# A change to a kernel

A Trainium2 kernel in raw Bass. Each change is traced through the code before it is run; then its result is given, and at the end why.

## The inputs

From the reference program:

~~~python
kernel_name = 'mk_gnn_preln_d2_gnn_r8_997d68'
~~~

The reference program's inputs, by name, type and shape:

~~~text
x: float32 [6250, 128]
src: int32 [100000]
dst: int32 [100000]
edge_attr_128: float32 [100000, 128]
L0_gnn_W1: float32 [2, 128, 128]
L0_gnn_b1: float32 [2, 128]
L0_gnn_gamma: float32 [2, 128]
L0_gnn_beta: float32 [2, 128]
L0_gnn_W2: float32 [2, 128, 128]
L0_gnn_b2: float32 [2, 128]
L1_gnn_w1a: float32 [128, 128]
L1_gnn_b1a: float32 [128]
L1_gnn_w1b: float32 [128, 128]
L1_gnn_b1b: float32 [128]
L1_gnn_eps1: float32 []
L1_gnn_w2a: float32 [128, 128]
L1_gnn_b2a: float32 [128]
L1_gnn_w2b: float32 [128, 128]
L1_gnn_b2b: float32 [128]
L1_gnn_eps2: float32 []
~~~

## The kernel

This version passes the check below. Parts that the changes do not touch are left out, as marked.

~~~python
from contextlib import ExitStack
from itertools import accumulate, groupby
from math import sqrt
import concourse.bass as bass
from concourse import mybir
ALU = mybir.AluOpType
ACT = mybir.ActivationFunctionType
AX_X = mybir.AxisListType.X
F32 = mybir.dt.float32
I32 = mybir.dt.int32
I16 = mybir.dt.int16
F16 = mybir.dt.float16
BF16 = mybir.dt.bfloat16
P = 128
NODES = 6250
EDGES = 100000
D = 128
EPP = 4
SUP = P * EPP
SUPERS = -(-EDGES // SUP)
TAIL_START = EDGES - SUP
OVERLAP = SUPERS * SUP - EDGES
SLOTS = 4
TURNS = SUPERS // SLOTS
HALVES = (range(0, 2), range(2, SLOTS))
WINDOWS = len(HALVES)
# ... lines 27 to 29 left out
PADDED = BLOCKS * P
# ... lines 31 to 33 left out
FIRST = P
SECOND = SUPERS - FIRST
LAST_BLOCK = NODES - (BLOCKS - 1) * P
# ... lines 37 to 56 stand in the diff
UNIT_SIZES = unit_sizes()
# ... lines 58 to 63 stand in the diff
    UNIT_RUNS.append((same[0], len(same), UNIT_END[same[0]] - n, n))
KEPT_TURNS = TURNS - SKIP
LEFT_PAIRS = KEPT_TURNS // 2
UPG = 12
KEPT = (LEFT_PAIRS + 1) * UPG
RING = 3
CELL_RING = 6
EDGE_TURNS = 2 * TURNS
RAW_TURNS = 2
ROW_SLOT = 2
ROW_TURNS = (25, TURNS - 1)
# ... lines 75 to 82 stand in the diff
    c0, c1 = LAYER_CHUNKS[layer], LAYER_CHUNKS[layer + 1]
    at = [c0 + (c1 - c0) * min(max(t - RAW_TURNS, 0), COUNT_TURNS) // COUNT_TURNS for t in (k, k + 1)]
    return range(at[0], at[1])
def slot_chunks(n, u):
# ... lines 87 to 100 stand in the diff
LN_EPS = 1e-5
BN_EPS = 1e-5
LAYERS = 4
# ... lines 104 to 110 stand in the diff
def group_cols(g):
    return g * GB * P, len(group_blocks(g)) * P
def real_cols(g):
    c0, n = group_cols(g)
    return min(n, NODES - c0)
def gnn_kernel(nc, x, src, dst, edge_attr, W1, b1, gamma, beta, W2, b2,
               w1a, b1a, w1b, b1b, eps1, w2a, b2a, w2b, b2b, eps2, out):
    with ExitStack() as ctx:
        ctx.enter_context(nc.allow_non_contiguous_dma(reason="columns of biases"))
        def sb(name, shape, dt=F32):
            return ctx.enter_context(nc.sbuf_tensor(name, shape, dt))
        def sem(name):
            return ctx.enter_context(nc.semaphore(name))
        count_store = nc.dram_tensor("count_store", [KEPT, P, CB], F16, kind="Internal").ap()
        table = nc.dram_tensor("node_table", [PADDED, D], F32, kind="Internal").ap()
        ident = sb("ident", [P, P])
# ... lines 127 to 132 stand in the diff
        bias_second = sb("bias_second", [P, LAYERS])
        bn_gamma = sb("bn_gamma", [P, 2])
        bn_beta = sb("bn_beta", [P, 2])
        bias_last = sb("bias_last", [P, D])
# ... lines 137 to 139 left out
        hid = sb("hid", [P, PADDED])
        raw = hid[:, 0:4 * SUP].bitcast(I32).rearrange("p (t e) -> p t e", t=4)
# ... lines 142 to 148 stand in the diff
        raw_neg_mean = hid[:, RAW0 + 9 * RAW_CHUNKS:RAW0 + 10 * RAW_CHUNKS]
        raw_var = hid[:, RAW0 + 10 * RAW_CHUNKS:RAW0 + 11 * RAW_CHUNKS]
        raw_rstd = hid[:, RAW0 + 11 * RAW_CHUNKS:RAW0 + 12 * RAW_CHUNKS]
        chunk_stat = sb("chunk_stat", [P, 2, 2 * EPP])
        win_stat = sb("win_stat", [P, 2, 3])
        src_all = sb("src_all", [P, SUPERS + SLOTS, EPP], I32)
        loc_all = sb("loc_all", [P, SUPERS, EPP])
# ... lines 156 to 171 stand in the diff
        rows_h = sb("rows_h", [P, BLOCKS, D])
        acc = sb("acc", [P, ACC])
        hid_rows = hid[:, :].rearrange("p (b d) -> p b d", d=D)
# ... lines 175 to 192 left out
        cells = cell_room[:, 0:CELL_RING * CB].rearrange("p (r c) -> p r c", c=CB)
        counts = [cell_room[:, 0:UPG * HALF_B * CW].rearrange("p (s c) -> p s c", s=UPG),
                  hid[:, :].bitcast(F16)[:, 0:UPG * (BLOCKS - HALF_B) * CW].rearrange("p (s c) -> p s c", s=UPG)]
        row_slot = sb("row_slot", [P, EPP * D])
        product = row_slot[:, 0:UPG * CW].rearrange("p (s c) -> p s c", s=UPG)
        count_out = sb("count_out", [P, 2, CB], F16)
# ... lines 199 to 206 stand in the diff
            "p (t u j d) -> p t u j d", t=RING, u=SLOTS, j=EPP)
        psG = ctx.enter_context(nc.psum_tensor("psG", [P, 4, 512], F32))
        psA = ctx.enter_context(nc.psum_tensor("psA", [P, 4, 512], F32))
        iota_bank = psG[:, 2, :].bitcast(I16)
# ... lines 211 to 228 left out
        unit_step = sem("unit_step")
        shift_ready = sem("shift_ready")
        flag_turned = sem("flag_turned")
        shift_turned = sem("shift_turned")
        flag_ready = sem("flag_ready")
        chunks_turned = sem("chunks_turned")
        cell_shift_ready = sem("cell_shift_ready")
        cell_shift_turned = sem("cell_shift_turned")
# ... lines 237 to 242 stand in the diff
        centred = sem("centred")
# ... lines 244 to 281 left out
        windows_opened = sem("windows_opened")
# ... lines 283 to 288 stand in the diff
        count_stored = [sem(f"count_stored{h}") for h in range(2)]
# ... lines 290 to 301 left out
        LAG = 2
        NSPLIT = len(SPLIT)
        CHUNK_ROWS = ((0, FIRST), (1, COUNTED - FIRST))
        STAT_COLS = ((0, 0, 0, 3, 2, 0), (1, 0, 3, 1, 0, 256), (2, 1, 0, 1, 1, 256), (3, 1, 1, 3, 3, 0))
        CHUNK_COLS = (((0, 0), (3, 400)), ((2, 0), (3, 432)))
# ... lines 307 to 309 left out
        def load_plan(eng):
            eng.wait_ge(plan_ready, 2)
# ... lines 312 to 326 left out
        def _(sp):
            def load_indices(arr, k, loaded):
                half = FIRST * SUP
                sp.dma_start(raw[:, k, :], arr[0:half].rearrange("(s e) -> s e", e=SUP)).then_inc(loaded, 16)
                sp.dma_start(raw[0:SECOND - 1, k + 1, :],
                             arr[half:half + (SECOND - 1) * SUP].rearrange("(s e) -> s e", e=SUP)).then_inc(loaded, 16)
                sp.dma_start(raw[SECOND - 1:SECOND, k + 1, :],
                             arr[TAIL_START:EDGES].rearrange("(s e) -> s e", s=1)).then_inc(loaded, 16)
            load_indices(src, 0, src_loaded)
            sp.wait_ge(pad_cleared, 1)
            for g in range(GROUPS):
# ... lines 338 to 341 left out
                else:
                    sp.dma_start(rows_x[0:LAST_BLOCK, b0, :], x[b0 * P:NODES, :]).then_inc(x_loaded[g], 16)
            load_indices(dst, 2, dst_loaded)
            for l in range(2):
                sp.dma_start(w_first[:, l, :], W1[l]).then_inc(params_loaded, 16)
                sp.dma_start(w_second[:, l, :], W2[l]).then_inc(params_loaded, 16)
# ... lines 348 to 369 left out
            def gather_rows(layer, t):
                for k, (first, used) in enumerate(zip(ROW_STARTS, ROW_TURNS)):
                    p0 = (t - first) * ROW_STEP
                    if not 0 <= p0 < P:
                        continue
                    if t == first:
                        sp.wait_ge(table_written, 16 * GROUPS * (layer + 1))
                        if layer or k:
                            last = (layer * TURNS + ROW_TURNS[k - 1] - (0 if k else TURNS)) * SLOTS + ROW_SLOT
                            sp.wait_ge(summed, last + 1)
# ... lines 380 to 387 left out
            def store_table(version):
                for g in range(GROUPS):
                    b0, nb = g * GB, len(group_blocks(g))
                    sp.wait_ge(rows_ready, version * LG + g + 1)
                    sp.dma_start(table_b[:, b0:b0 + nb, :], rows_h[:, b0:b0 + nb, :]).then_inc(table_written, 16)
            def edges(layer):
                for n in range(layer * TURNS, (layer + 1) * TURNS):
                    for k in units_in(turn_chunks(n)):
                        sp.wait_ge(count_evicted, k + 1)
                        sp.dma_start(count_store[k], count_out[:, k % 2, :]).then_inc(count_stored[k % 2], 16)
                    if n + RING < EDGE_TURNS:
                        sp.wait_ge(scattered[n % 2], sp.snap(rounds * (n // 2 + 1) + 1))
                        load_turn(n + RING)
                    gather_rows(layer, n % TURNS)
            def load_half(layer, k, h):
# ... lines 403 to 405 left out
                sp.wait_ge(counts_used[h], n)
# ... lines 407 to 409 left out
            def load_counts(layer):
                sp.wait_ge(parts_ready, (layer - 1) * NSPLIT)
# ... lines 412 to 419 left out
            rounds = load_rounds(sp)
            edges(0)
# ... lines 422 to 428 stand in the diff
            load_half(2, 0, 0)
# ... lines 430 to 434 left out
            for g in range(GROUPS):
                b0, nb = g * GB, len(group_blocks(g))
                sp.wait_ge(rows_ready, LAYERS * LG + g + 1)
# ... lines 438 to 440 left out
                else:
                    sp.dma_start(out[b0 * P:NODES, :], rows_h[0:LAST_BLOCK, b0, :]).then_inc(out_written, 16)
            sp.wait_ge(out_written, 16 * GROUPS)
        @block.gpsimd
        def _(pool):
# ... lines 446 to 448 left out
            nc.gpsimd.memset(ident[:, :], 0.0).then_inc(consts_made, 1)
            pool.wait_ge(consts_made, 3)
            nc.gpsimd.affine_select(out=ident[:, :], in_=ident[:, :], compare_op=ALU.not_equal, fill=1.0,
                                    base=0, pattern=[[-1, P]], channel_multiplier=1).then_inc(consts_made, 1)
            nc.gpsimd.iota(iota_c[:, :], pattern=[[1, IOTA]], base=0, channel_multiplier=0).then_inc(more_consts, 1)
# ... lines 454 to 459 stand in the diff
                    pool.wait_ge(table_written, 16 * GROUPS * 2)
                for n in range(layer * TURNS, (layer + 1) * TURNS):
                    if n == RAW_TURNS:
# ... lines 463 to 495 left out
        def _(act):
# ... lines 497 to 511 left out
            def centre_raw(n):
                act.wait_ge(raw_var_ready, n + 1)
                act.activation(raw_rstd, raw_var, ACT.Sqrt, bias=small_eps[:, 0:1]).then_inc(raw_std_ready, 1)
                for u in range(SLOTS):
                    for j in range(EPP):
                        c = u * EPP + j
                        last = act.activation(xg[:, n, u, j, :], xg[:, n, u, j, :], ACT.Relu, bias=raw_neg_mean[:, c:c + 1])
# ... lines 519 to 525 stand in the diff
                             ).then_inc(count_evicted, 1)
# ... lines 527 to 591 left out
            def hidden(layer, g):
                c0, w = group_cols(g)
                act.wait_ge(first_done, layer * LG + g + 1)
                bank = g % 4 if layer != 2 else g % 2
                act.activation(hid[:, c0:c0 + w], psG[:, bank, 0:w], ACT.Identity if layer < 2 else ACT.Relu,
                               bias=bias_first[:, layer:layer + 1]).then_inc(hid_ready, 1)
            def second_out(layer, g):
                c0, w = group_cols(g)
# ... lines 600 to 602 left out
            def rows_out(layer, g):
# ... lines 604 to 607 left out
                bank = g % 4 if layer != 2 else 2 + g % 2
                act.copy(rows_h[:, b0:b0 + nb, :], psG[:, bank, 0:nb * P].rearrange("p (b d) -> p b d", d=D)
                         ).then_inc(rows_ready, 1)
            def mlp(layer):
# ... lines 612 to 619 left out
                for g in range(GROUPS + behind):
                    if g < GROUPS and layer < 2:
                        c0, w = group_cols(g)
# ... lines 623 to 630 left out
            for g in range(GROUPS):
                c0, w = group_cols(g)
# ... lines 633 to 655 left out
        def _(dve):
            steps = [0]
            def link(ins):
                steps[0] += 1
                ins.then_inc(vec, 1)
                dve.wait_ge(vec, steps[0])
# ... lines 662 to 670 left out
            def norm_rows(q):
# ... lines 672 to 689 left out
                for g in range(GROUPS + LAG):
# ... lines 691 to 697 left out
                    if q == 1 and g >= LAG:
                        c0, w = group_cols(g - LAG)
# ... lines 700 to 702 left out
            def raw_statistics(n):
# ... lines 704 to 717 left out
                nc.vector.scalar_tensor_tensor(out=raw_var, in0=raw_tmp[:, 2, :], scalar=1.0 / D,
                                               in1=raw_var, op0=ALU.mult, op1=ALU.add).then_inc(raw_var_ready, 1)
# ... lines 720 to 750 left out
            def add_windows(layer, q, uses, adds):
# ... lines 752 to 754 left out
                for h, first in enumerate(firsts):
                    dve.wait_ge(window_added, dve.snap(adds + h + 1))
                    window_add(psG[:, q, h * WIN:(h + 1) * WIN], first, WIN).then_inc(window_added, 1)
# ... lines 758 to 761 left out
            def set_windows(n, r, rows, iota):
                q, super0 = n % 2, (n % TURNS) * SLOTS
                pair0 = super0 // 2
                nc.vector.tensor_scalar(first_i[:, q, :], pair_f[:, pair0:pair0 + WINDOWS],
                                        round_off[0:1, bass.DynSlice(r, 1)], float(NODES),
                                        ALU.add, ALU.min).then_inc(firsts_set[q], 1)
                loc = loc_all[:, super0:super0 + SLOTS, :].rearrange("p s j -> p (s j)")
                nc.vector.scalar_tensor_tensor(
# ... lines 770 to 773 left out
                    op0=ALU.subtract, op1=ALU.is_equal).then_inc(hot_set[q], 1)
            def chunk_rows(n):
                chunks = turn_chunks(n)
                if not chunks:
# ... lines 778 to 797 stand in the diff
                rows = xg[:, n % 2, u, :, :].rearrange("p j d -> p (j d)")
                if by_rows(n, u):
                    k, rows = ROW_TURNS.index(n % TURNS), row_slot[:, :]
                    dve.wait_ge(row_landed[k], 16 * SUP * (n // TURNS + 1))
                else:
# ... lines 803 to 815 stand in the diff
                            chunk_cells(c)
                        if n > RAW_TURNS:
# ... lines 818 to 820 left out
                            windows_of(layer, n, r, hot[:, n % 2, :, :, :])
# ... lines 822 to 827 stand in the diff
                with dve.Fori(0, rounds) as r:
# ... lines 829 to 834 left out
            def add_late_windows(q, uses, adds, firsts):
                dve.wait_ge(reduced[q], dve.snap(uses + 1))
                for h, first in enumerate(firsts):
                    dve.wait_ge(added, dve.snap(adds + (h + 1)))
                    window_add(psG[:, q, h * WIN:(h + 1) * WIN], first, WIN).then_inc(added, 1)
            def late_windows(layer, k, q):
# ... lines 841 to 844 left out
                with dve.Fori(0, rounds) as r:
                    uses = dve.snap(m + r)
                    add_late_windows(q, uses, dve.snap(r * WINDOWS + a), late_columns(q, uses))
                    nc.vector.tensor_scalar(first_i[:, q, :], pair_f[:, bass.DynSlice(pair0, WINDOWS)],
                                            round_off[0:1, bass.DynSlice(r, 1)], float(NODES),
                                            ALU.add, ALU.min).then_inc(firsts_ready[q], 1)
                    loc = loc_all[:, bass.DynSlice(super0, SLOTS), :].rearrange("p s j -> p (s j)")
                    nc.vector.scalar_tensor_tensor(
# ... lines 853 to 855 left out
                        op0=ALU.subtract, op1=ALU.is_equal).then_inc(hot_ready[q], 1)
            def add_units(layer, k, adds):
# ... lines 858 to 861 left out
                for w, first in enumerate(firsts):
                    dve.wait_ge(added, dve.snap(adds + (w + 1)))
                    window_add(product[:, w, :], first, CW).then_inc(added, 1)
            def counted_edges(layer):
# ... lines 866 to 876 left out
                end = dve.snap(pairs * pair_adds(rounds) + rounds * WINDOWS + before)
# ... lines 878 to 895 left out
            def mlp(layer):
                if layer < 2:
                    for g in range(GROUPS):
                        c0, _ = group_cols(g)
# ... lines 900 to 907 left out
                    nc.vector.tensor_tensor(bn_scale[:, :], bn_tmp[:, :], bn_gamma[:, layer:layer + 1], ALU.mult).then_inc(bn_step, 1)
                    dve.wait_ge(bn_step, 4 * layer + 3)
                    nc.vector.tensor_tensor(bn_tmp[:, :], bn_mv[:, 0:1], bn_scale[:, :], ALU.mult).then_inc(bn_step, 1)
                    dve.wait_ge(bn_step, 4 * layer + 4)
                    nc.vector.tensor_tensor(bn_shift[:, :], bn_beta[:, layer:layer + 1], bn_tmp[:, :], ALU.subtract).then_inc(bn_ready, 1)
# ... lines 913 to 933 left out
                else:
                    if layer == 2:
                        nc.vector.tensor_tensor(rows_x[:, :, :], rows_x[:, :, :],
                                                bias_last[:, :].unsqueeze(1).broadcast_to((P, BLOCKS, D)),
                                                ALU.add).then_inc(bias_added, 1)
                    behind = LAG + 1
                    for g in range(GROUPS + (behind if layer == 2 else 0)):
                        if g < GROUPS:
                            c0, w = group_cols(g)
                            dve.wait_ge(second_done, layer * LG + g + 1)
                            nc.vector.tensor_scalar(acc[:, c0:c0 + w], psA[:, g % 4, 0:w],
                                                    bias_second[:, layer:layer + 1], 0.0,
                                                    ALU.add, ALU.max).then_inc(next_ready, 1)
                        if layer == 2 and g >= behind:
                            c0, w = group_cols(g - behind)
                            dve.wait_ge(rows_turned, layer * LG + g - behind + 1)
                            nc.vector.tensor_scalar(acc[:, c0:c0 + w], acc[:, c0:c0 + w], one_eps[:, 1:2], None,
                                                    ALU.mult).then_inc(acc_scaled, 1)
# ... lines 952 to 958 left out
            for h, rows in halves:
# ... lines 960 to 971 stand in the diff
            for h, rows in halves:
# ... lines 973 to 982 left out
            link(nc.vector.tensor_tensor(pair_last_f[:, :], pair(last_f, 0, PAIRED), pair(last_f, 1, PAIRED), ALU.max))
            for k in range(2):
                nc.vector.tensor_tensor(pair(shift_f, k, PAIRED), pair(base_f, k, PAIRED), pair_f[:, :],
# ... lines 986 to 1028 stand in the diff
                nc.vector.tensor_copy(src_c[:, h * FIRST:h * FIRST + rows, :].rearrange("p s j -> p j s"),
                                      psG[:, bank, at:at + EPP * rows].rearrange("p (j s) -> p j s", j=EPP)).then_inc(src_cells, 1)
            dve.wait_ge(src_cells, 2)
            nc.vector.tensor_scalar(src_hi, src_c, P.bit_length() - 1, None, ALU.arith_shift_right).then_inc(src_cells, 1)
# ... lines 1033 to 1035 left out
            for h, rows in CHUNK_ROWS:
                bank, at = CHUNK_COLS[1][h]
                part = slice(h * FIRST, h * FIRST + rows)
                nc.vector.scalar_tensor_tensor(
# ... lines 1040 to 1042 left out
                    op0=ALU.mult, op1=ALU.add).then_inc(src_cells, 1)
            dve.wait_ge(src_cells, 6)
            dve.wait_ge(cell_shift_turned, 2)
            for bank in range(2):
                part = slice(bank * 512, min(CHUNKS, (bank + 1) * 512))
# ... lines 1048 to 1053 stand in the diff
            link(nc.vector.memset(loc_all[0:OVERLAP // EPP, SUPERS - 1, :], -1.0))
            dve.wait_ge(params_loaded, PARAMS)
            for k in range(2):
                link(nc.vector.tensor_scalar(one_eps[:, k:k + 1], eps_col[:, k:k + 1], 1.0, None, ALU.add))
            rounds = load_rounds(dve)
            for q in range(2):
# ... lines 1060 to 1066 stand in the diff
                    dve.wait_ge(consts_made, 4)
                elif layer == 1:
# ... lines 1069 to 1081 left out
        def _(pe):
# ... lines 1083 to 1097 left out
            def turn_rows(q):
                for g in range(GROUPS):
# ... lines 1100 to 1102 left out
                    for k, b in enumerate(group_blocks(g)):
                        last = nc.tensor.transpose(psG[:, g % 4, k * P:(k + 1) * P], rows_h[:, b, :], ident[:, :])
                    last.then_inc(cols_turned, 1)
# ... lines 1106 to 1124 stand in the diff
                with pe.Fori(0, rounds) as r:
                    pe.wait_ge(hot_set[q], pe.snap(rounds * (n // 2) + r + (spare_sets(layer, q) + 1)))
# ... lines 1127 to 1132 left out
                                    psG[:, q, h * WIN:(h + 1) * WIN], ea[:, t, u, j, :], rows[:, u, j, :],
                                    start=(u == slots[0] and j == 0), stop=(u == slots[-1] and j == EPP - 1))
# ... lines 1135 to 1140 stand in the diff
                out_cols = psA[:, 0, 0:UPG * CW].rearrange("p (s c) -> p s c", s=UPG)
                g = pe.snap(k + groups_before(layer, pairs) + 1)
# ... lines 1143 to 1175 left out
            def mlp(layer):
                if layer < 2:
                    pe.wait_ge(window_added, pe.snap(rounds * ((layer + 1) * TURNS * WINDOWS) + ((layer + 1) * 2 * WINDOWS + 1)))
                    pe.wait_ge(count_evicted, LAYER_UNITS[layer])
# ... lines 1180 to 1203 left out
            def first_product(layer, g, bank, banks):
                c0, w = group_cols(g)
# ... lines 1206 to 1209 left out
            def second_product(layer, g):
                c0, w = group_cols(g)
# ... lines 1212 to 1245 left out
            for h, rows in CHUNK_ROWS:
                for k, m, j, nj, bank, at in STAT_COLS:
                    for i in range(nj):
                        c0 = at + i * COUNTED + h * FIRST
                        col = m * EPP + j + i
# ... lines 1251 to 1257 stand in the diff
                             ).then_inc(shift_turned, 1)
            pe.wait_ge(loc_ready, 2)
            for k in range(2):
                for h, rows in CHUNK_ROWS:
                    bank, at = CHUNK_COLS[k][h]
                    for j in range(EPP):
                        last = nc.tensor.transpose(psG[:, bank, at + j * rows:at + (j + 1) * rows],
                                                   flt[0:rows, 2 * k + h, j * P:(j + 1) * P], ident[0:rows, 0:rows])
                last.then_inc(chunks_turned, 1)
# ... lines 1267 to 1276 stand in the diff
                if layer < 2:
# ... lines 1278 to 1303 left out
~~~

## The check

Each version is built for the chip and then run in the instruction-level simulator with its race detector on. The run must end, and the outputs must be finite and agree with the reference within bounds. A version can fail by a data race, a semaphore race, a deadlock, NaN or inf, wrong values, a read of memory that it has not written, or a refusal by the build. The simulator fills memory that was never written with NaN and refuses most reads of bytes that still belong to an earlier tile.

## Change 1, to the kernel above

~~~diff
--- before.py
+++ after.py
@@ -37,20 +37,25 @@
 SKIP = 34
 COUNTED = SKIP * SLOTS
 CHUNKS = COUNTED * EPP
-CW = 40
+CW = 38
+HALF = P // 2
+HALVES_OF = 2 * CHUNKS
 CB = BLOCKS * CW
 CBANKS = -(-CB // 512)
-IOTA = CB // 2
+IOTA = (CB // 2 + 3) // 4 * 4
+CELL_PARTS = ((0, IOTA), (IOTA, CB))
 def unit_sizes():
     sizes, c = [], 0
-    while c < CHUNKS:
+    while c < HALVES_OF:
         n = 1
-        while n < 16 and c + n < CHUNKS:
-            a, b = c * P / EDGES, (c + n + 1) * P / EDGES
+        while n < 32 and c + n < HALVES_OF:
+            a, b = c * HALF / EDGES, (c + n + 1) * HALF / EDGES
             degree = EDGES / (NODES * (a + b))
-            if NODES * (b * b - a * a) + 1 + 0.9 * sqrt((n + 1) * P) / degree > CW - 1:
+            if NODES * (b * b - a * a) + 1 + sqrt((n + 1) * HALF) / degree > CW - 1:
                 break
             n += 1
+        if c < CHUNKS <= c + n:
+            n -= (c + n) % 2
         sizes.append(n)
         c += n
     return sizes
@@ -58,6 +63,9 @@
 UNITS = len(UNIT_SIZES)
 UNIT_END = list(accumulate(UNIT_SIZES))
 UNIT_OF = [k for k, n in enumerate(UNIT_SIZES) for _ in range(n)]
+PIECES = [[(0, P)] if UNIT_OF[2 * c] == UNIT_OF[2 * c + 1] else [(0, HALF), (HALF, P)] for c in range(CHUNKS)]
+USED_AFTER = list(accumulate(map(len, PIECES)))
+UNIT_USED = [USED_AFTER[(e - 1) // 2] - e % 2 for e in UNIT_END]
 UNIT_RUNS = []
 for n, same in groupby(range(UNITS), key=lambda k: UNIT_SIZES[k]):
     same = list(same)
@@ -75,8 +83,8 @@
 ROW_STARTS = (2, 26)
 ROW_STEP = 6
 RAW_CHUNKS = SLOTS * EPP
-LAYER_UNITS = [min(range(UNITS), key=lambda k: abs(2 * UNIT_END[k] - CHUNKS)) + 1, UNITS]
-LAYER_CHUNKS = [0] + [UNIT_END[k - 1] for k in LAYER_UNITS]
+LAYER_UNITS = [min((k for k in range(UNITS) if UNIT_END[k] % 2 == 0), key=lambda k: abs(UNIT_END[k] - CHUNKS)) + 1, UNITS]
+LAYER_CHUNKS = [0] + [UNIT_END[k - 1] // 2 for k in LAYER_UNITS]
 COUNT_TURNS = TURNS - 1 - RAW_TURNS
 def turn_chunks(n):
     layer, k = divmod(n, TURNS)
@@ -87,14 +95,17 @@
     chunks = turn_chunks(n)
     return [c for i, c in enumerate(chunks) if 1 + i * (SLOTS - 1) // len(chunks) == u]
 def units_in(chunks):
-    return [UNIT_OF[c] for c in chunks if c + 1 in UNIT_END]
+    return [UNIT_OF[e] for c in chunks for e in (2 * c, 2 * c + 1) if e + 1 in UNIT_END]
 def by_rows(n, u):
     return u == ROW_SLOT and n % TURNS in ROW_TURNS
 def landed(n, u):
     return sum(not by_rows(t, u) for t in range(n % 2, n + 1, 2))
+def parted(chunks):
+    return [c for c in chunks if len(PIECES[c]) > 1]
 def hots(n):
     return sum(len(turn_chunks(t)) > 0 for t in range(n + 1))
 MOST_CHUNKS = max(len(turn_chunks(n)) for n in range(EDGE_TURNS))
+MOST_HOTS = max(len(turn_chunks(n)) + len(parted(turn_chunks(n))) for n in range(EDGE_TURNS))
 SPLIT = [(0, 13), (13, 25), (25, 37), (37, BLOCKS)]
 HALF_B = SPLIT[1][1]
 PARTS = 3
@@ -104,7 +115,7 @@
 assert TURNS % 2 == 1 and 2 * SLOTS * EPP * WIN <= CELL_RING * CB
 assert SUPERS % SLOTS == 0 and OVERLAP % EPP == 0 and SECOND <= P
 assert FIRST <= COUNTED < SUPERS and UNITS == KEPT and KEPT_TURNS % 2 == 1 and SKIP % 2 == 0
-assert CB % 2 == 0 and IOTA <= 1024 and MOST_CHUNKS <= CELL_RING and EPP * D == 512
+assert CB % 2 == 0 and CB - IOTA <= IOTA <= 1024 and MOST_CHUNKS <= CELL_RING and EPP * D == 512
 assert CBANKS == 4 and UPG * CW <= 512 and HALF_B * UPG >= CELL_RING * BLOCKS // 2
 def group_blocks(g):
     return range(g * GB, min((g + 1) * GB, BLOCKS))
@@ -127,6 +138,7 @@
         iota_c = sb("iota_c", [P, IOTA], I16)
         round_off = sb("round_off", [P, BLOCKS + 1])
         ones_row = sb("ones_row", [1, P])
+        half_rows = sb("half_rows", [1, 2, P])
         w_first = sb("w_first", [P, LAYERS, D])
         w_second = sb("w_second", [P, LAYERS, D])
         bias_first = sb("bias_first", [P, LAYERS])
@@ -142,7 +154,7 @@
         flt = hid[:, 4 * SUP:8 * SUP].rearrange("p (t e) -> p t e", t=4)
         src_c = hid[:, 8 * SUP:8 * SUP + CHUNKS].bitcast(I32).rearrange("p (s j) -> p s j", j=EPP)
         src_hi = hid[:, 8 * SUP + CHUNKS:8 * SUP + 2 * CHUNKS].bitcast(I32).rearrange("p (s j) -> p s j", j=EPP)
-        cell_shift_f = hid[0:1, 8 * SUP + 2 * CHUNKS:8 * SUP + 3 * CHUNKS]
+        edge_cell = hid[:, 8 * SUP:8 * SUP + CHUNKS]
         RAW0 = 8 * SUP + 3 * CHUNKS + SUPERS
         raw_stats = hid[:, RAW0:RAW0 + 6 * RAW_CHUNKS].rearrange("p (c k) -> p c k", k=6)
         raw_tmp = hid[:, RAW0 + 6 * RAW_CHUNKS:RAW0 + 9 * RAW_CHUNKS].rearrange("p (k c) -> p k c", k=3)
@@ -156,16 +168,18 @@
         base_f = hid[0:1, 8 * SUP + 3 * CHUNKS:8 * SUP + 3 * CHUNKS + SUPERS]
         pair_f = sb("pair_f", [1, PAIRED])
         spare = hid[0:1, 0:4 * SUP]
-        unit_f = spare[:, 0:3 * KEPT].rearrange("o (k s) -> o k s", k=3)
+        unit_f = spare[:, 0:KEPT]
         unit_i = sb("unit_i", [1, KEPT], I32)
         shift_f = spare[:, SUP:SUP + SUPERS]
         last_f = spare[:, SUP + SUPERS:SUP + 2 * SUPERS]
         pair_last_f = spare[:, 0:PAIRED]
         reached_f = spare[:, PAIRED:PAIRED + BLOCKS]
-        chunk_f = spare[:, SUP + 2 * SUPERS:SUP + 2 * SUPERS + 2 * CHUNKS].rearrange("o (m c) -> o m c", m=2)
+        chunk_f = spare[:, SUP + 2 * SUPERS:SUP + 2 * SUPERS + HALVES_OF]
+        cell_shift_f = chunk_f
         plan_f = sb("plan_f", [1, 4])
         plan_i = sb("plan_i", [1, 4], I32)
         use_counts = sb("use_counts", [P, 1])
+        fit_max = sb("fit_max", [P, 1])
         cell_all = sb("cell_all", [P, CHUNKS])
         src_lo_all = sb("src_lo_all", [P, CHUNKS])
         rows_x = sb("rows_x", [P, BLOCKS, D])
@@ -199,8 +213,8 @@
         xp_room = sb("xp_room", [P, BLOCKS * PARTS * D], BF16)
         xp = xp_room[:, :].rearrange("p (b q d) -> p b q d", q=PARTS, d=D)
         w_rows = xp_room[:, 0:8 * D].bitcast(F32).rearrange("p (k d) -> p k d", d=D)
-        src_hot = xp_room[:, 8 * D:(8 + 2 * MOST_CHUNKS) * D].bitcast(F16).rearrange("p (h j d) -> p h j d", h=2, d=D)
-        LN0 = (8 + 2 * MOST_CHUNKS) * D
+        src_hot = xp_room[:, 8 * D:(8 + 2 * MOST_HOTS) * D].bitcast(F16).rearrange("p (h j d) -> p h j d", h=2, d=D)
+        LN0 = (8 + 2 * MOST_HOTS) * D
         ln_stats = xp_room[:, LN0:LN0 + 12 * BLOCKS].bitcast(F32).rearrange("p (b k) -> p b k", k=6)
         RING0 = LN0 + 5 * D
         ea = xp_room[:, RING0:RING0 + 2 * RING * SLOTS * EPP * D].bitcast(F32).rearrange(
@@ -237,6 +251,8 @@
         rounds_ready = sem("rounds_ready")
         more_consts = sem("more_consts")
         plan_ready = sem("plan_ready")
+        fit_step = sem("fit_step")
+        fit_turned = sem("fit_turned")
         vec = sem("vec")
         ln_var_ready = sem("ln_var_ready")
         ln_std_ready = sem("ln_std_ready")
@@ -283,6 +299,7 @@
         windows_cleared = sem("windows_cleared")
         edges_added = sem("edges_added")
         src_hot_ready = sem("src_hot_ready")
+        parts_hot = sem("parts_hot")
         cells_ready = sem("cells_ready")
         cells_used = sem("cells_used")
         count_evicted = sem("count_evicted")
@@ -422,7 +439,7 @@
             store_table(1)
             edges(1)
             skipped, pairs, use = load_plan(sp)
-            sp.wait_ge(cells_used, CHUNKS)
+            sp.wait_ge(cells_used, USED_AFTER[-1])
             sp.wait_ge(hot_set[1], sp.snap(rounds * TURNS + 1))
             for h in range(2):
                 sp.wait_ge(count_stored[h], 16 * len(range(h, UNITS, 2)))
@@ -454,6 +471,10 @@
             nc.gpsimd.iota(round_off[:, :], pattern=[[WIN, BLOCKS + 1]], base=0, channel_multiplier=0,
                            allow_small_or_imprecise_dtypes=True).then_inc(more_consts, 1)
             nc.gpsimd.memset(ones_row[:, :], 1.0).then_inc(more_consts, 1)
+            nc.gpsimd.memset(half_rows[:, 0, 0:HALF], 1.0).then_inc(more_consts, 1)
+            nc.gpsimd.memset(half_rows[:, 0, HALF:P], 0.0).then_inc(more_consts, 1)
+            nc.gpsimd.memset(half_rows[:, 1, 0:HALF], 0.0).then_inc(more_consts, 1)
+            nc.gpsimd.memset(half_rows[:, 1, HALF:P], 1.0).then_inc(more_consts, 1)
             pool.wait_ge(src_ready, 2)
             for layer in range(2):
                 if layer == 1:
@@ -519,7 +540,7 @@
                     last.then_inc(raw_centred, 1)
             def units_out(chunks):
                 for k in units_in(chunks):
-                    act.wait_ge(cells_used, UNIT_END[k])
+                    act.wait_ge(cells_used, UNIT_USED[k])
                     if k >= 2:
                         act.wait_ge(count_stored[k % 2], 16 * (k // 2))
                     act.copy(count_out[:, k % 2, :], psA[:, :, :].rearrange("p k c -> p (k c)")[:, 0:CB]
@@ -778,20 +799,30 @@
                     return
                 slot = hots(n) % 2
                 if n >= 2 and turn_chunks(n - 2):
-                    dve.wait_ge(cells_used, turn_chunks(n - 2)[-1] + 1)
+                    dve.wait_ge(cells_used, USED_AFTER[turn_chunks(n - 2)[-1]])
                 elif hots(n) > 2:
-                    dve.wait_ge(cells_used, [c for t in range(n - RAW_TURNS) for c in turn_chunks(t)][-1] + 1)
-                nc.vector.tensor_tensor(
-                    src_hot[:, slot, 0:len(chunks), :],
-                    iota_bank[:, 0:P].unsqueeze(1).broadcast_to((P, len(chunks), P)),
-                    src_lo_all[:, chunks[0]:chunks[-1] + 1].unsqueeze(2).broadcast_to((P, len(chunks), P)),
-                    ALU.is_equal).then_inc(src_hot_ready, 1)
+                    dve.wait_ge(cells_used, USED_AFTER[[c for t in range(n - RAW_TURNS) for c in turn_chunks(t)][-1]])
+                def rows_hot(at, c0, c1):
+                    return nc.vector.tensor_tensor(
+                        src_hot[:, slot, at:at + c1 - c0, :],
+                        iota_bank[:, 0:P].unsqueeze(1).broadcast_to((P, c1 - c0, P)),
+                        src_lo_all[:, c0:c1].unsqueeze(2).broadcast_to((P, c1 - c0, P)), ALU.is_equal)
+                last = rows_hot(0, chunks[0], chunks[-1] + 1)
+                if parted(chunks):
+                    for i, c in enumerate(parted(chunks)):
+                        last = rows_hot(len(chunks) + i, c, c + 1)
+                    last.then_inc(parts_hot, 1)
+                    dve.wait_ge(parts_hot, sum(len(parted(turn_chunks(t))) > 0 for t in range(n + 1)))
+                    for i, c in enumerate(parted(chunks)):
+                        nc.vector.memset(src_hot[HALF:P, slot, c - chunks[0], :], 0.0)
+                        last = nc.vector.memset(src_hot[0:HALF, slot, len(chunks) + i, :], 0.0)
+                last.then_inc(src_hot_ready, 1)
             def chunk_cells(c):
                 if c >= CELL_RING:
-                    dve.wait_ge(cells_used, c - CELL_RING + 1)
-                for h in range(2):
-                    nc.vector.tensor_scalar(cells[:, c % CELL_RING, h * IOTA:(h + 1) * IOTA], iota_bank[:, 0:IOTA],
-                                            float(h * IOTA), cell_all[:, c:c + 1], ALU.add, ALU.is_equal
+                    dve.wait_ge(cells_used, USED_AFTER[c - CELL_RING])
+                for c0, c1 in CELL_PARTS:
+                    nc.vector.tensor_scalar(cells[:, c % CELL_RING, c0:c1], iota_bank[:, 0:c1 - c0],
+                                            float(c0), cell_all[:, c:c + 1], ALU.add, ALU.is_equal
                                             ).then_inc(cells_ready, 1)
             def slot_sum(n, u):
                 dve.wait_ge(ea_staged, (n - RAW_TURNS) * SLOTS + u + 1)
@@ -803,13 +834,23 @@
                     dve.wait_ge(gathered[n % 2][u], 16 * EPP * landed(n, u))
                 nc.vector.tensor_tensor(ea[:, n % RING, u, :, :].rearrange("p j d -> p (j d)"), ea_stage, rows,
                                         ALU.add).then_inc(summed, 1)
+            def choose_plan():
+                dve.wait_ge(fit_turned, 1)
+                nc.vector.tensor_reduce(plan_f[:, 2:3], psA[0:1, 3, 0:P], AX_X, ALU.max).then_inc(fit_step, 1)
+                dve.wait_ge(fit_step, 3)
+                nc.vector.tensor_scalar(plan_f[:, 3:4], plan_f[:, 2:3], float(CW), None, ALU.is_lt).then_inc(flag_ready, 1)
+                dve.wait_ge(flag_ready, 1)
+                nc.vector.tensor_copy(plan_i[:, 3:4], plan_f[:, 3:4])
+                nc.vector.tensor_scalar(plan_i[:, 1:2], plan_f[:, 3:4], float(SKIP), None, ALU.mult).then_inc(plan_ready, 1)
+                nc.vector.tensor_scalar(plan_i[:, 2:3], plan_f[:, 3:4], -float(SKIP // 2), float(TURNS // 2), ALU.mult,
+                                        ALU.add).then_inc(plan_ready, 1)
             def edges(layer):
                 clear_windows(layer)
                 final = (layer + 1) * TURNS - 1
                 for n in range(layer * TURNS, final + 1):
                     chunk_rows(n)
                     if n == final:
-                        dve.wait_ge(cells_used, LAYER_CHUNKS[layer + 1])
+                        dve.wait_ge(cells_used, USED_AFTER[LAYER_CHUNKS[layer + 1] - 1])
                         windows_of(layer, n, dve.snap(rounds * 0), last_hot)
                     for u in range(SLOTS):
                         for c in slot_chunks(n, u):
@@ -822,6 +863,10 @@
                     if n == 0:
                         for u in range(SLOTS):
                             slot_sum(RAW_TURNS, u)
+                        choose_plan()
+                    elif n == 1:
+                        dve.wait_ge(flag_turned, 1)
+                        nc.vector.tensor_copy(use_counts[:, :], psA[:, 2, 0:1]).then_inc(flag_ready, 1)
                 q = 1 - final % 2
                 add_windows(layer, q, dve.snap(rounds * ((final + 2 - q) // 2)),
                             dve.snap(rounds * (final * WINDOWS) + (2 * layer + 1) * WINDOWS))
@@ -960,12 +1005,11 @@
                 f = flt[0:rows, 2 + h, :]
                 st = win_stat[0:rows, h, :]
                 chunk = chunk_stat[0:rows, h, :]
-                by_chunk = f.rearrange("p (j e) -> p j e", j=EPP)
+                by_half = f.rearrange("p (j e) -> p j e", e=HALF)
                 link(nc.vector.tensor_copy(f, raw[0:rows, 2 + h, :]))
-                nc.vector.tensor_reduce(chunk[:, 0:EPP], by_chunk, AX_X, ALU.min)
-                link(nc.vector.tensor_reduce(chunk[:, EPP:2 * EPP], by_chunk, AX_X, ALU.max))
-                nc.vector.tensor_reduce(st[:, 0:1], chunk[:, 0:EPP], AX_X, ALU.min)
-                link(nc.vector.tensor_reduce(st[:, 1:2], chunk[:, EPP:2 * EPP], AX_X, ALU.max))
+                nc.vector.tensor_reduce(st[:, 1:2], f, AX_X, ALU.max)
+                link(nc.vector.tensor_reduce(chunk, by_half, AX_X, ALU.min))
+                link(nc.vector.tensor_reduce(st[:, 0:1], chunk, AX_X, ALU.min))
                 nc.vector.tensor_tensor(st[:, 2:3], st[:, 1:2], st[:, 0:1], ALU.subtract).then_inc(stat_ready, 1)
                 nc.vector.tensor_scalar(f, f, st[:, 0:1], None, ALU.subtract).then_inc(loc_float, 1)
             raw_statistics(0)
@@ -986,43 +1030,32 @@
                                         ALU.subtract).then_inc(shift_ready, 1)
             link(nc.vector.tensor_tensor(pair_last_f[:, :], pair_last_f[:, :], pair_f[:, :], ALU.subtract))
             link(nc.vector.tensor_reduce(plan_f[:, 0:1], pair_last_f[:, :], AX_X, ALU.max))
-            dve.wait_ge(more_consts, 3)
+            dve.wait_ge(more_consts, 7)
             link(nc.vector.tensor_scalar(reached_f[:, :], round_off[0:1, 0:BLOCKS], plan_f[:, 0:1], None, ALU.is_le))
             link(nc.vector.tensor_reduce(plan_f[:, 1:2], reached_f[:, :], AX_X, ALU.add))
             nc.vector.tensor_copy(plan_i[:, 0:1], plan_f[:, 1:2]).then_inc(rounds_ready, 1)
             raw_sums(0)
             raw_statistics(1)
-            by_super = chunk_f[:, :, :].rearrange("o m (s j) -> o m s j", j=EPP)
+            by_super = chunk_f.rearrange("o (s j) -> o s j", j=2 * EPP)
             for k, m, j, nj, bank, at in STAT_COLS:
-                nc.vector.tensor_copy(by_super[:, m, :, j:j + nj],
+                nc.vector.tensor_copy(by_super[:, :, m * EPP + j:m * EPP + j + nj],
                                       psA[0:1, bank, at:at + nj * COUNTED].rearrange("o (j s) -> o s j", j=nj)
                                       ).then_inc(unit_step, 1)
             dve.wait_ge(unit_step, len(STAT_COLS))
             for k0, nk, c0, m in UNIT_RUNS:
-                for k, op in ((0, ALU.min), (1, ALU.max)):
-                    nc.vector.tensor_reduce(unit_f[:, k, k0:k0 + nk],
-                                            chunk_f[:, k, c0:c0 + nk * m].rearrange("o (u c) -> o u c", c=m), AX_X, op
-                                            ).then_inc(unit_step, 1)
-            dve.wait_ge(unit_step, len(STAT_COLS) + 2 * len(UNIT_RUNS))
+                nc.vector.tensor_reduce(unit_f[:, k0:k0 + nk],
+                                        chunk_f[:, c0:c0 + nk * m].rearrange("o (u c) -> o u c", c=m), AX_X, ALU.min
+                                        ).then_inc(unit_step, 1)
+            dve.wait_ge(unit_step, len(STAT_COLS) + len(UNIT_RUNS))
             for k0, nk, c0, m in UNIT_RUNS:
                 nc.vector.tensor_copy(cell_shift_f[:, c0:c0 + nk * m].rearrange("o (u c) -> o u c", c=m),
-                                      unit_f[:, 0, k0:k0 + nk].unsqueeze(2).broadcast_to((1, nk, m))).then_inc(unit_step, 1)
-            nc.vector.tensor_copy(unit_i[:, :], unit_f[:, 0, :])
-            nc.vector.tensor_tensor(unit_f[:, 2, :], unit_f[:, 1, :], unit_f[:, 0, :], ALU.subtract).then_inc(unit_step, 1)
-            dve.wait_ge(unit_step, len(STAT_COLS) + 3 * len(UNIT_RUNS) + 1)
-            nc.vector.tensor_tensor(cell_shift_f.rearrange("o (s j) -> o s j", j=EPP),
-                                    base_f[:, 0:COUNTED].unsqueeze(2).broadcast_to((1, COUNTED, EPP)),
-                                    cell_shift_f.rearrange("o (s j) -> o s j", j=EPP), ALU.subtract).then_inc(cell_shift_ready, 1)
-            link(nc.vector.tensor_reduce(plan_f[:, 2:3], unit_f[:, 2, :], AX_X, ALU.max))
-            nc.vector.tensor_scalar(plan_f[:, 3:4], plan_f[:, 2:3], float(CW), None, ALU.is_lt).then_inc(flag_ready, 1)
-            dve.wait_ge(flag_ready, 1)
-            nc.vector.tensor_copy(plan_i[:, 3:4], plan_f[:, 3:4])
-            nc.vector.tensor_scalar(plan_i[:, 1:2], plan_f[:, 3:4], float(SKIP), None, ALU.mult).then_inc(plan_ready, 1)
-            nc.vector.tensor_scalar(plan_i[:, 2:3], plan_f[:, 3:4], -float(SKIP // 2), float(TURNS // 2), ALU.mult,
-                                    ALU.add).then_inc(plan_ready, 1)
+                                      unit_f[:, k0:k0 + nk].unsqueeze(2).broadcast_to((1, nk, m))).then_inc(unit_step, 1)
+            nc.vector.tensor_copy(unit_i[:, :], unit_f).then_inc(unit_step, 1)
+            dve.wait_ge(unit_step, len(STAT_COLS) + 2 * len(UNIT_RUNS) + 1)
+            nc.vector.tensor_tensor(cell_shift_f.rearrange("o (s j) -> o s j", j=2 * EPP),
+                                    base_f[:, 0:COUNTED].unsqueeze(2).broadcast_to((1, COUNTED, 2 * EPP)),
+                                    cell_shift_f.rearrange("o (s j) -> o s j", j=2 * EPP), ALU.subtract).then_inc(cell_shift_ready, 1)
             raw_sums(1)
-            dve.wait_ge(flag_turned, 1)
-            nc.vector.tensor_copy(use_counts[:, :], psA[:, 2, 0:1]).then_inc(flag_ready, 1)
             dve.wait_ge(chunks_turned, 2)
             for h, rows in CHUNK_ROWS:
                 bank, at = CHUNK_COLS[0][h]
@@ -1048,6 +1081,10 @@
                 nc.vector.tensor_tensor(cell_all[:, part], cell_all[:, part], psA[:, bank, 0:part.stop - part.start],
                                         ALU.add).then_inc(src_cells, 1)
             dve.wait_ge(src_cells, 8)
+            nc.vector.scalar_tensor_tensor(out=edge_cell, in0=src_hi.rearrange("p s j -> p (s j)"), scalar=-float(CW),
+                                           in1=cell_all[:, :], op0=ALU.mult, op1=ALU.add).then_inc(fit_step, 1)
+            dve.wait_ge(fit_step, 1)
+            nc.vector.tensor_reduce(fit_max[:, :], edge_cell, AX_X, ALU.max).then_inc(fit_step, 1)
             dve.wait_ge(shift_turned, 1)
             link(nc.vector.tensor_tensor(loc_all[:, :, :], loc_all[:, :, :],
                                          psG[:, 1, 0:SUPERS].unsqueeze(2).broadcast_to((P, SUPERS, EPP)), ALU.add))
@@ -1060,7 +1097,7 @@
                 dve.sem_inc(firsts_set[q], 1)
                 dve.sem_inc(firsts_ready[q], 1)
             dve.sem_inc(window_added, 1)
-            dve.wait_ge(more_consts, 3)
+            dve.wait_ge(more_consts, 7)
             for layer in range(LAYERS):
                 if layer in (0, 2):
                     dve.wait_ge(cols_ready, (layer // 2 + 1) * LG)
@@ -1106,19 +1143,22 @@
             def build_counts(n):
                 chunks = turn_chunks(n)
                 for i, c in enumerate(chunks):
-                    k = UNIT_OF[c]
-                    first, end = UNIT_END[k] - UNIT_SIZES[k], UNIT_END[k]
                     if i == 0:
                         pe.wait_ge(src_hot_ready, hots(n))
-                    if c == first and k > 0:
-                        pe.wait_ge(count_evicted, k)
-                    pe.wait_ge(cells_ready, 2 * (c + 1))
-                    for bank in range(CBANKS):
-                        c0 = bank * 512
-                        w = min(512, CB - c0)
-                        last = nc.tensor.matmul(psA[:, bank, 0:w], src_hot[:, hots(n) % 2, i, :],
-                                                cells[:, c % CELL_RING, c0:c0 + w], start=(c == first), stop=(c == end - 1))
-                    last.then_inc(cells_used, 1)
+                    for p0, p1 in PIECES[c]:
+                        k = UNIT_OF[2 * c + p0 // HALF]
+                        first = 2 * c + p0 // HALF == UNIT_END[k] - UNIT_SIZES[k]
+                        end = 2 * c + p1 // HALF == UNIT_END[k]
+                        if first and k > 0:
+                            pe.wait_ge(count_evicted, k)
+                        pe.wait_ge(cells_ready, 2 * (c + 1))
+                        at = len(chunks) + parted(chunks).index(c) if p0 else i
+                        for bank in range(CBANKS):
+                            c0 = bank * 512
+                            w = min(512, CB - c0)
+                            last = nc.tensor.matmul(psA[:, bank, 0:w], src_hot[:, hots(n) % 2, at, :],
+                                                    cells[:, c % CELL_RING, c0:c0 + w], start=first, stop=end)
+                        last.then_inc(cells_used, 1)
             def edge_windows(layer, n):
                 q, t = n % 2, n % RING
                 rows = last_hot if n == (layer + 1) * TURNS - 1 else hot[:, q, :, :, :]
@@ -1135,6 +1175,12 @@
                     last.then_inc(scattered[q], 1)
             def edges(layer):
                 for n in range(layer * TURNS, (layer + 1) * TURNS):
+                    if n == 1:
+                        pe.wait_ge(flag_ready, 1)
+                        nc.tensor.matmul(psA[:, 2, 0:1], ones_row[0:1, :], plan_f[0:1, 3:4], start=True, stop=True
+                                         ).then_inc(flag_turned, 1)
+                    elif n == RAW_TURNS:
+                        pe.wait_ge(flag_ready, 2)
                     build_counts(n)
                     edge_windows(layer, n)
             def multiply_counts(layer, k, h):
@@ -1251,7 +1297,7 @@
                         last = nc.tensor.matmul(psA[0:1, bank, c0:c0 + rows], chunk_stat[0:rows, h, col:col + 1],
                                                 ident[0:rows, 0:rows], start=(h == 0), stop=True, skip_group_check=True)
             last.then_inc(base_turned, 1)
-            pe.wait_ge(more_consts, 3)
+            pe.wait_ge(more_consts, 7)
             pe.wait_ge(shift_ready, 2)
             pe.wait_ge(weights_ready, 4)
             nc.tensor.matmul(psG[:, 1, 0:SUPERS], ones_row[0:1, :], shift_f[0:1, :], start=True, stop=True
@@ -1267,10 +1313,13 @@
             pe.wait_ge(cell_shift_ready, 1)
             for bank in range(2):
                 part = slice(bank * 512, min(CHUNKS, (bank + 1) * 512))
-                nc.tensor.matmul(psA[:, bank, 0:part.stop - part.start], ones_row[0:1, :], cell_shift_f[0:1, part],
-                                 start=True, stop=True).then_inc(cell_shift_turned, 1)
-            pe.wait_ge(flag_ready, 1)
-            nc.tensor.matmul(psA[:, 2, 0:1], ones_row[0:1, :], plan_f[0:1, 3:4], start=True, stop=True).then_inc(flag_turned, 1)
+                for h in range(2):
+                    last = nc.tensor.matmul(psA[:, bank, 0:part.stop - part.start], half_rows[0:1, h, :],
+                                            cell_shift_f.rearrange("o (c h) -> o c h", h=2)[0:1, part, h],
+                                            start=(h == 0), stop=(h == 1))
+                last.then_inc(cell_shift_turned, 1)
+            pe.wait_ge(fit_step, 2)
+            nc.tensor.matmul(psA[0:1, 3, 0:P], fit_max[:, :], ident[:, :], start=True, stop=True).then_inc(fit_turned, 1)
             pe.wait_ge(weights_ready, 4)
             rounds = load_rounds(pe)
             for layer in range(LAYERS):
~~~

### Trace

1. The diff in order.
- Constants: CW 40 to 38. Units are counted in 64-edge halves (HALVES_OF = 1088). IOTA is rounded up to a multiple of 4, and CELL_PARTS replaces two equal parts.
- PIECES, USED_AFTER and UNIT_USED are new. LAYER_UNITS and units_in are restated in halves; parted and MOST_HOTS follow from PIECES.
- SBUF: half_rows and fit_max are new. cell_shift_f moves onto chunk_f, edge_cell onto src_c's bytes, and src_hot grows.
- Semaphores: fit_step, fit_turned and parts_hot are new; more_consts reaches 7.
- SP and ACT waits on cells_used are restated.
- DVE: chunk_rows, chunk_cells, choose_plan, the use_counts copy at n == 1, half statistics, unit_step totals, edge_cell and fit_max.
- PE: build_counts by pieces, the flag matmul at n == 1, a two-step shift matmul, and the fit matmul into psA bank 3.

2. Does `UNITS == KEPT` still hold? TURNS = 49, KEPT_TURNS = 15, LEFT_PAIRS = 7, KEPT = 96. The break test reduces to: size m is allowed while 2c+m <= 56250/(4m+0.5*sqrt(m)).
- By hand the ends are 32, 64, ..., 224 (7 units), then 252, 277, 300, 322, 342, 361, 379, 396, 412, 428, 443, 458, 472, 486, 499, 512, 525, 537 (25 units).
- From 537 the size is 12, giving 549. This straddles 544 and is odd, so it is cut to 548 (26).
- Then 560; five of 11 to 615 (32); six of 10 to 675 (38); eight of 9 to 747 (46); twelve of 8 to 843 (58); seventeen of 7 to 962 (75); 126/6 = 21 more. Total 96. The assert holds.

3. The layer split: the even end nearest 544 is 548, so LAYER_CHUNKS = [0, 274, 544]. With 46 counting turns, 274/46 gives at most 6 chunks a turn, so `MOST_CHUNKS <= CELL_RING` holds.

4. Other asserts and sizes. CB = 49*38 = 1862, so CBANKS = 4. IOTA = 932 and CB-IOTA = 930. UPG*CW = 456. xp_room has 18816 elements; the ring takes 12288 and the rest is (13+2*MOST_HOTS)*128. MOST_HOTS is at most 12, which needs 37*128 = 4736 of the 6528 left. A cell slot is 3724 bytes and the second part starts at 1864; both are multiples of 4. half_rows adds 1 KiB, while count_out and iota_c shrink. cell_room's declaration is left out.

5. Half statistics. `by_half` gives [rows, 8, 64], reduced to the 8 columns of chunk_stat; column 2j+h is half h of chunk j. PE reads `col = m * EPP + j + i`, and DVE writes `by_super[:, :, m * EPP + j:...]`, so the flat index is 8s+2j+h = 2c+h. The order agrees. The maximum into st[:, 1:2] precedes the linked ops on the same engine, so `link` covers it before the subtract.

6. Is chunk_f overwritten while still needed? spare's chunk_f spans 904 to 1992, inside 2048. The reductions read it, `len(STAT_COLS) + len(UNIT_RUNS)` waits for all of them, then the copies write cell_shift_f over it. Copies plus the unit_i copy give `2 * len(UNIT_RUNS) + 1`, and the next wait names exactly that. unit_f (0:96) overlaps pair_last_f and reached_f, whose readers were linked or earlier.

7. The shift matmul: half_rows[h] has ones on columns 64h to 64h+63; the moving operand is cell_shift_f with step 2. The first has start, the second accumulates, so partition p gets its half's shift. The PSUM page of the Trainium skill describes start as clearing the bits and the next matmul as adding; only one group is open in that bank. half_rows is filled by four Pool memsets, and `pe.wait_ge(more_consts, 7)` stands before the use: 3 + 4 = 7.

8. edge_cell lands on src_c. Its readers are src_hi and the low part; increments run 2, 3, 4, 6, 8, and `src_cells, 8` precedes the write. The value is cell_all - 38*src_hi = dst - unit minimum, whose maximum is the old span. `fit_step` reaches 1, is waited on, then 2; PE waits for 2 before reading fit_max. Every partition and counted column of cell_all is written. The first sum with src_hi is left out and is taken to use CW by name.

9. PSUM around the fit. psA bank 3 last held the statistics, read by the by_super copies; PE passed `cell_shift_ready` after them. Banks 0 and 1 are read before fit_step. choose_plan reads bank 3 after fit_turned. Flag order: PE at n == 1 waits for flag_ready 1, writes bank 2, and DVE reads it after flag_turned, giving flag_ready 2. Chunks begin at turn 2, since turns 0 and 1 have `max(t - RAW_TURNS, 0)` = 0, and PE waits for `flag_ready, 2` before build_counts(2). No bank is shared at once.

10. Can that handshake deadlock? PE turn 1 waits for DVE's turn 0, including slot_sum(2, u). That sum needs gathers that reuse xg half 0, not PE turn 1. PE turn 1 already needs hot_set[1], which DVE sets in its own turn 1, after those sums. DVE's wait on flag_turned stands after its turn 1 loop, and PE raises it at the start of turn 1, needing nothing of DVE's turn 1. No cycle appears.

11. load_plan waits for plan_ready 2, now raised in turn 0. SP calls it after edges(1); PE's printed start has only load_rounds. ACT's call and the readers of use_counts are left out, so no reader before turn 1 is shown.

12. Pieces. Take chunk 138: halves 276 and 277, with UNIT_END 277. PIECES are (0,64) and (64,128). The first piece has end = (277 == 277), stop. The second takes the next unit: first is true, and it waits for count_evicted k. ACT waits for UNIT_USED = USED_AFTER[138] - 1, which is the first piece alone, so the eviction goes ahead and PE resumes. For an even end, 252, it is USED_AFTER[125]. Last: end 1088, USED_AFTER[543], as SP waits.

13. chunk_rows for a parted chunk. All hot rows are written, the last increments parts_hot, and the wait counts turns with parted chunks up to n, one increment each. Only then do memsets zero partitions 64:128 of the original and 0:64 of the copy; starts 64 and 0 are legal. The last memset raises src_hot_ready; ScalarE/VectorE queues are stated as strict FIFO, so earlier memsets are behind it. PE indexes the copy as `len(chunks) + parted(chunks).index(c)`, the slot written. Reuse after two turns waits for USED_AFTER of the old last chunk, both pieces included.

14. The cell ring: chunk c waits for USED_AFTER[c-6], both pieces. The second piece of c-6 may need an eviction of a unit ending inside c-6, which ACT meets about one turn earlier; count_stored follows from SP in that turn. ACT's exact place for units_out is left out, but its own waits are met. LAYER_CHUNKS[1]-1 = 273 ends at 548 and is whole, so the final wait and `count_evicted, LAYER_UNITS` agree.

15. Weighing. Asserts, counts and PSUM order all close. If a span does not fit 38, the flag chooses the uncounted path, so values stay right. The riskiest new access is the shared use of psA banks 2 and 3 by the late plan against build_counts, closed by `pe.wait_ge(flag_ready, 2)` at turn 2. What remains is unseen readers of use_counts and plan_i. The forecast is a pass.

Verdict before the run: it passes the check (chance of passing: 82 in 100).

### Result

The version passed the check.

## Why change 1 passed

A near version failed with a data race:

~~~text
PsumBankConflict: PSUM bank conflict (core 0): PE WRITE(psA) and the earlier PE WRITE(psA) both use PSUM bank 4, partitions 0-31, and nothing orders them: the earlier instruction is PE instruction #2352 and engine PE is only synchronized with PE instructions through #2351. PSUM collision: two Tensor Engine matmuls from different row tiles (stationary operands at SBUF partitions 64 and 0, tiling mode 64x128) write the same PSUM bank quadrant (partitions 0-127 and 0-127) without ordering. The PE array runs different row tiles of one tiling mode concurrently; on trn2 this is NRT error 1004 (PSUM_COLLISION) at 4 or more fp32 columns per matmul and silently wrong sums at 1-2 columns.
[cut]
~~~

From that version to this one:

~~~diff
--- before.py
+++ after.py
@@ -101,7 +101,10 @@
 def landed(n, u):
     return sum(not by_rows(t, u) for t in range(n % 2, n + 1, 2))
+def parted(chunks):
+    return [c for c in chunks if len(PIECES[c]) > 1]
 def hots(n):
     return sum(len(turn_chunks(t)) > 0 for t in range(n + 1))
 MOST_CHUNKS = max(len(turn_chunks(n)) for n in range(EDGE_TURNS))
+MOST_HOTS = max(len(turn_chunks(n)) + len(parted(turn_chunks(n))) for n in range(EDGE_TURNS))
 SPLIT = [(0, 13), (13, 25), (25, 37), (37, BLOCKS)]
 HALF_B = SPLIT[1][1]
@@ -211,6 +214,6 @@
         xp = xp_room[:, :].rearrange("p (b q d) -> p b q d", q=PARTS, d=D)
         w_rows = xp_room[:, 0:8 * D].bitcast(F32).rearrange("p (k d) -> p k d", d=D)
-        src_hot = xp_room[:, 8 * D:(8 + 2 * MOST_CHUNKS) * D].bitcast(F16).rearrange("p (h j d) -> p h j d", h=2, d=D)
-        LN0 = (8 + 2 * MOST_CHUNKS) * D
+        src_hot = xp_room[:, 8 * D:(8 + 2 * MOST_HOTS) * D].bitcast(F16).rearrange("p (h j d) -> p h j d", h=2, d=D)
+        LN0 = (8 + 2 * MOST_HOTS) * D
         ln_stats = xp_room[:, LN0:LN0 + 12 * BLOCKS].bitcast(F32).rearrange("p (b k) -> p b k", k=6)
         RING0 = LN0 + 5 * D
@@ -297,4 +300,5 @@
         edges_added = sem("edges_added")
         src_hot_ready = sem("src_hot_ready")
+        parts_hot = sem("parts_hot")
         cells_ready = sem("cells_ready")
         cells_used = sem("cells_used")
@@ -799,9 +803,19 @@
                 elif hots(n) > 2:
                     dve.wait_ge(cells_used, USED_AFTER[[c for t in range(n - RAW_TURNS) for c in turn_chunks(t)][-1]])
-                nc.vector.tensor_tensor(
-                    src_hot[:, slot, 0:len(chunks), :],
-                    iota_bank[:, 0:P].unsqueeze(1).broadcast_to((P, len(chunks), P)),
-                    src_lo_all[:, chunks[0]:chunks[-1] + 1].unsqueeze(2).broadcast_to((P, len(chunks), P)),
-                    ALU.is_equal).then_inc(src_hot_ready, 1)
+                def rows_hot(at, c0, c1):
+                    return nc.vector.tensor_tensor(
+                        src_hot[:, slot, at:at + c1 - c0, :],
+                        iota_bank[:, 0:P].unsqueeze(1).broadcast_to((P, c1 - c0, P)),
+                        src_lo_all[:, c0:c1].unsqueeze(2).broadcast_to((P, c1 - c0, P)), ALU.is_equal)
+                last = rows_hot(0, chunks[0], chunks[-1] + 1)
+                if parted(chunks):
+                    for i, c in enumerate(parted(chunks)):
+                        last = rows_hot(len(chunks) + i, c, c + 1)
+                    last.then_inc(parts_hot, 1)
+                    dve.wait_ge(parts_hot, sum(len(parted(turn_chunks(t))) > 0 for t in range(n + 1)))
+                    for i, c in enumerate(parted(chunks)):
+                        nc.vector.memset(src_hot[HALF:P, slot, c - chunks[0], :], 0.0)
+                        last = nc.vector.memset(src_hot[0:HALF, slot, len(chunks) + i, :], 0.0)
+                last.then_inc(src_hot_ready, 1)
             def chunk_cells(c):
                 if c >= CELL_RING:
@@ -1139,9 +1153,10 @@
                             pe.wait_ge(count_evicted, k)
                         pe.wait_ge(cells_ready, 2 * (c + 1))
+                        at = len(chunks) + parted(chunks).index(c) if p0 else i
                         for bank in range(CBANKS):
                             c0 = bank * 512
                             w = min(512, CB - c0)
-                            last = nc.tensor.matmul(psA[:, bank, 0:w], src_hot[p0:p1, hots(n) % 2, i, :],
-                                                    cells[p0:p1, c % CELL_RING, c0:c0 + w], start=first, stop=end)
+                            last = nc.tensor.matmul(psA[:, bank, 0:w], src_hot[:, hots(n) % 2, at, :],
+                                                    cells[:, c % CELL_RING, c0:c0 + w], start=first, stop=end)
                         last.then_inc(cells_used, 1)
             def edge_windows(layer, n):
~~~

The likeliest place to break was `build_counts`, where a chunk split between two units issues two matmul groups into the same psA banks. The near version took the operands as `src_hot[p0:p1, ...]` and `cells[p0:p1, ...]`. For a split chunk the stationary operand then started at partition 0 or 64, so first and second pieces were different row tiles. The two pieces of one chunk have `pe.wait_ge(count_evicted, k)` between them; a unit that begins with a second piece and ends a few chunks later with a first piece has no such wait, so that is likely the pair reported. Its message says so: "stationary operands at SBUF partitions 64 and 0, tiling mode 64x128", both writing PSUM bank 4, partitions 0-127, with PE synchronized only through #2351 and the earlier write being #2352.

The deciding rule is on the PSUM page of the Trainium skill and in the message: different row tiles must not write one bank at the same time, and software must order them.

This version keeps all 128 rows in both operands: `src_hot[:, hots(n) % 2, at, :]` and `cells[:, c % CELL_RING, c0:c0 + w]`. The halves are separated by data instead. `chunk_rows` makes a second one-hot copy and zeroes rows 64 to 127 of the original and 0 to 63 of the copy, after the wait on `parts_hot` and before `src_hot_ready`. `MOST_HOTS` makes room for the copies. Every such matmul is then a full-row one, and the skill has matmuls complete in program order.

On a chip. No chip run of this version is shown, and a pass in the simulator leaves that open.

The trace in hindsight. No single step decided it: step 13 checks the masked copies, the slot index and `src_hot_ready`, and step 12 the unit order, but neither asks which row tile each piece occupies, the risk the near version met. Step 15 names the shared use of psA banks 2 and 3 as riskiest instead.

Recounted, one clause is false: step 6 says that `unit_f` (0:96) overlaps `reached_f`. `pair_f[:, pair0:pair0 + WINDOWS]` reaches column 98 in the last turn, so PAIRED is at least 98, `reached_f` starts there, and `unit_f` overlaps `pair_last_f` alone; the order that step 6 relies on is unharmed. The other counts hold: the unit walk again gives 96, matching the assert that passed, and `more_consts` 3 + 4 = 7 and the `unit_step` totals agree.

Steps 4, 8, 10, 11 and 14 rested partly on left-out lines (cell_room's declaration, the first sum with `src_hi`, the waits of Pool's gathers, the callers of `load_plan` and readers of `use_counts`, the place of `units_out`). The pass settles those doubts for the simulated run.

To carry over. When a change splits a matmul's contraction rows into pieces that write the same PSUM bank, check where each piece's stationary operand starts: different row tiles of one tiling mode that write the same bank quadrant need ordering, while full-row operands with masked data stay in one row tile.
